# A change to a kernel

A Trainium2 kernel in raw Bass. Each change is traced through the code before it is run; then its result is given, and at the end why.

## The inputs

From the reference program:

~~~python
kernel_name = 'mk_adaln_d1_jaxref_r4_cf851a'
_drawn_inputs = setup_inputs
def setup_inputs(seed: int=0):
    np.random.seed(seed)
    _w = jnp.asarray
    def _L0_attn_setup():
        import jax, jax.numpy as jnp
        import numpy as np
        B, SQ, H = (2, 512, 512)
        NH = 16
        HN = H // NH
        key = jax.random.key(seed)
        ks = jax.random.split(key, 6)
        query = jax.random.normal(ks[0], (B, SQ, H), dtype=jnp.float32)
        k_in = jax.random.normal(ks[1], (B, SQ, H), dtype=jnp.float32)
        v_in = jax.random.normal(ks[2], (B, SQ, H), dtype=jnp.float32)
        Wqkv = jax.random.normal(ks[3], (3 * H, H), dtype=jnp.float32) * (1.0 / np.sqrt(H))
        Wproj = jax.random.normal(ks[4], (H, H), dtype=jnp.float32) * (1.0 / np.sqrt(H))
        bproj = jnp.zeros((H,), dtype=jnp.float32)
        return {'query': query, 'key': k_in, 'value': v_in, 'Wqkv': Wqkv, 'Wproj': Wproj, 'bproj': bproj}
    _L0_attn_in = _L0_attn_setup()
    def _L0_ffn_setup():
        import jax, jax.numpy as jnp
        import numpy as np
        B, S, D, H = (4, 512, 512, 2048)
        def fwht(x):
            orig_shape = x.shape
            n = orig_shape[-1]
            x = x.reshape(-1, n)
            h = 1
            while h < n:
                xb = x.reshape(-1, n // (2 * h), 2, h)
                a = xb[:, :, 0, :]
                b = xb[:, :, 1, :]
                x = jnp.stack([a + b, a - b], axis=2).reshape(-1, n)
                h *= 2
            scale = jnp.asarray(1.0 / np.sqrt(n), dtype=x.dtype)
            return (x * scale).reshape(orig_shape)
        key = jax.random.key(seed)
        kx, k1, k2, k3 = jax.random.split(key, 4)
        x = jax.random.normal(kx, (B, S, D), dtype=jnp.float32)
        W1 = jax.random.normal(k1, (H, D), dtype=jnp.float32) * (1.0 / np.sqrt(D))
        W2 = jax.random.normal(k2, (D, H), dtype=jnp.float32) * (1.0 / np.sqrt(H))
        W3 = jax.random.normal(k3, (H, D), dtype=jnp.float32) * (1.0 / np.sqrt(D))
        return {'x': x, 'W1': W1, 'W2': W2, 'W3': W3}
    _L0_ffn_in = _L0_ffn_setup()
    _L0_c = _w((lambda *s: np.random.randn(*s).astype(np.float32) * 0.05)(2, 512))
    _L0_wmod = _w((lambda *s: np.random.randn(*s).astype(np.float32) * 0.05)(512, 6 * 512) * 512 ** (-0.5))
    _d = {'L0_attn_query': _L0_attn_in['query'], 'L0_attn_key': _L0_attn_in['key'], 'L0_attn_value': _L0_attn_in['value'], 'L0_attn_Wqkv': _L0_attn_in['Wqkv'], 'L0_attn_Wproj': _L0_attn_in['Wproj'], 'L0_attn_bproj': _L0_attn_in['bproj'], 'L0_ffn_W1': _L0_ffn_in['W1'], 'L0_ffn_W2': _L0_ffn_in['W2'], 'L0_ffn_W3': _L0_ffn_in['W3'], 'L0_c': _L0_c, 'L0_wmod': _L0_wmod}
    _x0 = _d['L0_attn_query']
    _d['L0_attn_query'] = jax.random.normal(jax.random.fold_in(jax.random.key(seed), 1), (2, 2048, 512), dtype=_x0.dtype)
    del _x0
    return _d
def setup_inputs(seed=0):
    import zlib
    import numpy as np
    out = dict(_drawn_inputs(seed))
    spreads = {'L0_attn_bproj': (0.0, 1.191)}
    factors = {'L0_attn_Wqkv': 3.951, 'L0_attn_Wproj': 3.93}
    for name, (base, spread) in spreads.items():
        noise = np.random.default_rng([zlib.crc32(name.encode()), seed]).standard_normal(out[name].shape)
        drawn = base * np.exp(spread * noise) if base else spread * noise
        out[name] = jnp.asarray(drawn.astype(out[name].dtype))
    for name, factor in factors.items():
        out[name] = (out[name] * factor).astype(out[name].dtype)
    return out
~~~

## The kernel

This version passes the check below. Parts that the changes do not touch are left out, as marked.

~~~python
from contextlib import ExitStack
import concourse.bass as bass
from concourse import mybir
ALU = mybir.AluOpType
ACT = mybir.ActivationFunctionType
X = mybir.AxisListType.X
F32 = mybir.dt.float32
F32R = mybir.dt.float32r
P = 128
B, S, D = 2, 2048, 512
NH, HD = 16, 32
HID = 2048
DC = D // P
HC = HID // P
TK = 4
TOK = TK * P
ST = S // TOK
TILES = B * ST
HEADS = B * NH
KT = S // P
QJ = S // TOK
EPS = 1e-5
HI, LO = 0, 1
# ... lines 24 to 29 left out
    last = None
# ... lines 31 to 38 left out
def prepare(nc, ins, keep, scratch):
    ident, wqk, wv, wp, shift, scale1 = (keep[k] for k in ("ident", "wqk", "wv", "wp", "shift", "scale1"))
    NAT, FULL, OB, BANKS, PIECES, STAGES = 4, 4, 4, 6, 4, 4
# ... lines 42 to 49 left out
    def act_reads(n):
        kind, _, c = jobs[n]
        return {"w2": 1 - c % 2, "rows": 2, "turn": len(SHIFTS), "had": 1 - c % 2}[kind]
    def dve_reads(n):
        kind, _, c = jobs[n]
# ... lines 55 to 59 left out
    with ExitStack() as ctx:
        def sb(name, shape, dt=F32):
            return ctx.enter_context(nc.sbuf_tensor(name, shape, dt))
        def sem(name):
            return ctx.enter_context(nc.semaphore(name))
# ... lines 65 to 80 left out
        ps = ctx.enter_context(nc.psum_tensor("ps_prep", [P, BANKS, D], F32))
# ... lines 82 to 110 left out
        with nc.Block() as block:
            @block.sync
            def _(sp):
# ... lines 114 to 117 left out
                def load_rows(m):
# ... lines 119 to 123 left out
                    else:
                        src = ins["wqkv"].rearrange("(j h t d) n -> j t h d n", h=TK, t=3, d=HD)
# ... lines 126 to 136 left out
                sp.dma_start(bpb[:, :], ins["bproj"].partition_broadcast(2 * HD)).then_inc(const_in, 16)
# ... lines 138 to 196 left out
            def _(act):
                for n in range(0, HC, 2):
                    act.wait_ge(job_pe, n + 1)
                    act.activation(w2a[:, n, :], ps[:, n % BANKS, :], ACT.Copy).then_inc(job_act, 1)
# ... lines 201 to 203 left out
                for r, n in enumerate(row_jobs):
                    src = ps[:, n % BANKS, :]
                    act.wait_ge(job_pe, n + 1)
                    act.activation(target(n)[HI], by_chunk(src), ACT.Copy).then_inc(job_act, 1)
                    if r >= FULL:
                        act.wait_ge(row_low, r - FULL + 1)
                    act.activation(full[:, r % FULL, :], src, ACT.Copy).then_inc(job_act, 1)
                act.wait_ge(mod_mm, DC)
                act.activation(mod[:, :], pmod[:, 0, :], ACT.Copy).then_inc(mod_read, 1)
                act.activation(graw[:, :], pmod[0:2 * HD, 1, :], ACT.Copy).then_inc(mod_read, 1)
                act.wait_ge(job_pe, turn_job + 1)
                for g, x in enumerate(SHIFTS):
                    src = by_chunk(ps[:, turn_job % BANKS, :])[:, :, g * HD:g * HD + B]
                    scale = x in (CA, CB)
                    dst = (scale1 if scale else shift)[:, x, :].rearrange("p (c b) -> p c b", b=B)
                    if scale:
                        act.activation(dst, src, ACT.Identity, bias=one[:, 0:1]).then_inc(job_act, 1)
                    else:
                        act.activation(dst, src, ACT.Copy).then_inc(job_act, 1)
# ... lines 223 to 228 left out
            def _(dve):
# ... lines 230 to 234 left out
                def butterfly(m):
                    stage, minus = m // 2, m % 2
                    h = 1 << stage
                    src, dst = (w2a[:, :, :].rearrange("p c n -> p (c n)"), w2b[:, :])
                    if stage % 2:
                        src, dst = dst, src
                    src = src.rearrange("p (n t w) -> p t n w", t=2, w=h * D)
                    dst = dst.rearrange("p (n t w) -> p t n w", t=2, w=h * D)
                    if m:
                        dve.wait_ge(fly, m)
                    dve.tensor_tensor(dst[:, minus], src[:, 0], src[:, 1],
                                      ALU.subtract if minus else ALU.add).then_inc(fly, 1)
# ... lines 247 to 263 left out
                dve.tensor_tensor(gbias[:, :], gain[:, :], bpb[:, :], ALU.mult).then_inc(gains_done, 1)
                for j in range(1, HC, 2):
                    transformed(dve, j)
                    dve.tensor_scalar(ob[:, j % OB, :], ps[:, (first_had + j) % BANKS, :], HID ** -0.5, None,
                                      ALU.mult).then_inc(job_dve, 1)
# ... lines 269 to 292 left out
def norm_stats(dve, chain, rooted, t, x, st, mv, dev, rstd, nmr):
    base = LINKS * t
    for k in range(TK):
        last = dve.bn_stats(st[:, k, :], x[:, k, :])
# ... lines 297 to 300 left out
        last = dve.bn_aggr(mv[:, k, :], st[:, k, :])
    last.then_inc(chain, 1)
    dve.wait_ge(chain, base + 2)
    dve.tensor_scalar(dev, mv[:, :, 1], EPS, None, ALU.add).then_inc(chain, 1)
# ... lines 305 to 308 left out
def project_qkv(nc, ins, keep, scratch):
    ident, wqk, wv, shift, scale1 = (keep[k] for k in ("ident", "wqk", "wv", "shift", "scale1"))
# ... lines 311 to 315 left out
    BANKS = 4
    OB = 4
    with ExitStack() as ctx:
        def sb(name, shape, dt=F32):
            return ctx.enter_context(nc.sbuf_tensor(name, shape, dt))
        def sem(name):
            return ctx.enter_context(nc.semaphore(name))
# ... lines 323 to 328 left out
        ps = ctx.enter_context(nc.psum_tensor("ps_qkv", [P, BANKS, TOK], F32))
        pt = ctx.enter_context(nc.psum_tensor("ps_ht", [P, DC, TOK], F32))
# ... lines 331 to 340 left out
        with nc.Block() as block:
            @block.sync
            def _(sp):
# ... lines 344 to 346 left out
                def store(s, b):
                    for j in range(NQK):
                        sp.wait_ge(out_lo, NJ * (2 * s + b) + j + 1)
                        dst = scratch["q" if j < 4 else "k"]
                        r0 = b * NH * HD + (j % 4) * P
                        sp.dma_start(dst[:, r0:r0 + P, bass.ds(s * TOK, TOK)].rearrange("l r n -> r l n"),
                                     raw(ob[:, j % OB, :, :])).then_inc(ob_out[j % OB], 16)
                    sp.wait_ge(out_hi, NJ * (2 * s + b + 1))
                    sp.dma_start(scratch["v"][b * NH:(b + 1) * NH, :, bass.ds(s * TK * HD, TK * HD)].rearrange(
# ... lines 356 to 368 left out
            def _(pe):
                def turn(s, b, fresh=False):
# ... lines 371 to 375 left out
                    for c in range(DC):
                        for k in range(TK):
                            last = pe.transpose(pt[:, c, k * P:(k + 1) * P], xn[:, b, k, c * P:(c + 1) * P],
                                                ident[:, :])
# ... lines 380 to 397 left out
                def tile(s, b, nxt, fresh=False):
                    for j in range(NJ):
                        results(s, b, j, fresh)
                        if j == MID and nxt:
                            turn(*nxt)
                turn(0, 0, True)
# ... lines 404 to 411 left out
            def _(act):
# ... lines 413 to 423 left out
                def high_parts(s, b, fresh=False):
# ... lines 425 to 427 left out
                    for c in range(DC):
                        act.wait_ge(turned, DC * t + c + 1)
                        act.activation(ht[:, b, HI, c, :], pt[:, c, :], ACT.Identity,
                                       bias=shift[:, SA, B * c + b:B * c + b + 1],
                                       scale=scale1[:, CA, B * c + b:B * c + b + 1]).then_inc(h_hi, 1)
                def tile(s, b, nxt, fresh=False):
                    if nxt:
                        normalise(*nxt, fresh and b == 0)
                    for j in range(NJ):
                        n = NJ * (2 * s + b) + j
                        act.wait_ge(mm, n + 1)
                        if j < NQK:
                            if not (fresh and b == 0 and j < OB):
                                act.wait_ge(ob_out[j % OB], 16 * (2 * (2 * s + b) + j // OB))
                            act.activation(ob[:, j % OB, HI, :], ps[:, j % BANKS, :], ACT.Copy).then_inc(out_hi, 1)
                        else:
                            if j == NQK and not fresh:
                                act.wait_ge(v_out[b], 16 * s)
                            act.activation(vst[:, b, :, j - NQK, :],
                                           ps[:, j % BANKS, :].rearrange("p (h d) -> p h d", h=NH),
                                           ACT.Copy).then_inc(out_hi, 1)
# ... lines 449 to 460 left out
            def _(dve):
# ... lines 462 to 468 left out
                def low_parts(s, b, fresh=False):
                    t = 2 * s + b
                    for c in range(DC):
                        dve.wait_ge(h_hi, DC * t + c + 1)
                        dve.tensor_scalar(full[:, c, :], pt[:, c, :], scale1[:, CA, B * c + b:B * c + b + 1],
                                          shift[:, SA, B * c + b:B * c + b + 1], ALU.mult,
                                          ALU.add).then_inc(h_full, 1)
                    for c in range(DC):
                        dve.wait_ge(h_full, DC * t + c + 1)
                        dve.tensor_tensor(ht[:, b, LO, c, :], full[:, c, :], ht[:, b, HI, c, :],
                                          ALU.subtract).then_inc(h_lo, 1)
                def tile(s, b, nxt, fresh=False):
                    if nxt:
                        measure(*nxt, fresh and b == 0)
                    for j in range(NJ):
                        n = NJ * (2 * s + b) + j
                        dve.wait_ge(out_hi, n + 1)
                        if j < NQK:
                            dve.tensor_tensor(ob[:, j % OB, LO, :], ps[:, j % BANKS, :], ob[:, j % OB, HI, :],
                                              ALU.subtract).then_inc(out_lo, 1)
                        else:
                            dve.wait_ge(out_lo, n)
                            dve.memset(mark[:, :], 0.0).then_inc(out_lo, 1)
                        if j == MID + 1 and nxt:
                            low_parts(*nxt)
                low_parts(0, 0)
                tile(0, 0, (0, 1), True)
                tile(0, 1, (1, 0), True)
                with dve.Fori(1, ST - 1) as s:
                    tile(s, 0, (s, 1))
                    tile(s, 1, (s + 1, 0))
                tile(ST - 1, 0, (ST - 1, 1))
                tile(ST - 1, 1, None)
SLOTS, RING = 4, 8
NM = KT * QJ
# ... lines 504 to 518 stand in the diff
        for i, k in enumerate(g):
            n += i > 0
            if k == kt:
                return n + (i == 0)
    raise ValueError(kt)
def bursts(last):
    own = [[] for _ in range(PAIRS)]
# ... lines 526 to 554 stand in the diff
        def sem(name):
            return ctx.enter_context(nc.semaphore(name))
        qst = sb("qst", [KR + 2, SLOTS, S], F32R)
# ... lines 558 to 564 stand in the diff
        recc = sb("recc", [P, 2, KT])
        mxp = sb("mxp", [P, 2, KT, QJ])
        mx = sb("mx", [P, 2, KT])
        mrow = sb("mrow", [KT, 2, P], F32R)
        ones = sb("ones", [P, HD])
# ... lines 570 to 576 stand in the diff
        scores = sem("b_scores")
        exp_done = sem("b_exp_done")
        mm_max = sem("b_mm_max")
        mx_done = sem("b_mx_done")
        mx_all = sem("b_mx_all")
        mx_turned = sem("b_mx_turned")
        m_split = sem("b_m_split")
# ... lines 584 to 589 stand in the diff
        sum_out = [sem(f"b_sum_out{i}") for i in range(2)]
        out_done = [sem(f"b_out_done{i}") for i in range(2)]
        sums_in = sem("b_sums_in")
        inverted = sem("b_inverted")
        rec_out = [sem(f"b_rec_out{i}") for i in range(2)]
        def heads(eng, step):
            for r in range(SLOTS):
                step(r, 0, r)
            with eng.Fori(1, HEADS // SLOTS - 1) as i:
                for r in range(SLOTS):
                    step(i * SLOTS + r, i, r)
            i = HEADS // SLOTS - 1
            for r in range(SLOTS):
                step(i * SLOTS + r, i, r)
        def exists(g):
# ... lines 605 to 616 stand in the diff
                def load(g, slot):
                    rows = bass.ds(g * HD, HD)
                    q, k = scratch["q"], scratch["k"]
                    for r, part in enumerate((HI, LO, HI)):
                        sp.dma_start(raw(qst[r * HD:(r + 1) * HD, slot, :]), q[part, rows, :]).then_inc(loaded[slot], 16)
                    for r, part in enumerate((HI, HI, LO)):
                        sp.dma_start(raw(kst[r * HD:(r + 1) * HD, slot, :]), k[part, rows, :]).then_inc(loaded[slot], 16)
                    sp.dma_start(v[:, slot, :, :].rearrange("p k d -> p (k d)"),
                                 scratch["v"][bass.ds(g, 1)].rearrange("o p n -> (o p) n")).then_inc(loaded[slot], 16)
                def max_row(g, slot):
                    sp.wait_ge(m_split, 2 * (g + 1))
                    for part in (HI, LO):
                        r = KR + part
                        sp.dma_start(raw(qst[r:r + 1, slot, :]).rearrange("o (t n) -> o t n", t=KT),
                                     raw(mrow[:, part, :])).then_inc(m_row, 16)
                def store_ctx(g, par, pair):
                    sp.wait_ge(ctx_read, g + 1)
                    for j in range(QJ):
                        sp.dma_start(scratch["ctx"][par, bass.ds(pair * HD, HD), j * TOK:(j + 1) * TOK],
                                     ctxo[j * HD:(j + 1) * HD, par, :]).then_inc(out_done[par], 16)
                def store_sum(g, par):
                    sp.wait_ge(sum_read, g + 1)
                    sp.dma_start(scratch["sum"][bass.ds(g, 1), :].rearrange("o (j n) -> (o j) n", j=QJ),
                                 sumo[0:P:HD, par, :]).then_inc(sum_out[par], 16)
                def fetch_sum(g, par, nth):
                    sp.wait_ge(sum_out[par], 16 * nth)
                    sp.dma_start(sumc[:, par, :], scratch["sum"][bass.ds(g, 1), :].rearrange(
                        "o (p n) -> (o p) n", p=P)).then_inc(sums_in, 16)
                def store_rec(g, par):
                    sp.wait_ge(inverted, g + 1)
                    sp.dma_start(scratch["rec"][bass.ds(g, 1), :].rearrange("o (p n) -> (o p) n", p=P),
                                 recc[:, par, :]).then_inc(rec_out[par], 16)
                def step(g, i, r):
                    par = (r - 1) % 2
                    if exists(g - 1):
                        if exists(g + 3):
# ... lines 653 to 672 stand in the diff
                sp.wait_ge(rec_out[0], 16 * HEADS // 2)
                sp.wait_ge(rec_out[1], 16 * (HEADS // 2 - 1))
            @block.tensor
            def _(pe):
                def maximum(h, slot, u, bank):
                    qt, kc = u // QJ, u % QJ
                    pe.matmul(pmax[:, bank, :], qst[0:KR, slot, qt * P:(qt + 1) * P],
# ... lines 680 to 705 stand in the diff
                    kt, j = n // QJ, n % QJ
                    if n == 0:
                        pe.wait_ge(m_row, 32 * (g + 1))
                    if n >= ER:
                        pe.wait_ge(exp_done, NM * g + n - ER + 1)
                    elif exists(g - 1):
                        pe.wait_ge(exp_done, NM * g + (0 if r == 0 else n - ER + 1))
                    pe.matmul(pexp[:, score_bank(r, n), :], kst[:, r, kt * P:(kt + 1) * P],
                              qst[:, r, j * TOK:(j + 1) * TOK], start=True, stop=True).then_inc(scores, 1)
                def weigh(g, slot, kt):
                    pe.wait_ge(exp_done, NM * g + QJ * (kt + 1))
                    if kt == 0 and exists(g - 1):
                        pe.wait_ge(ctx_read, g)
                    for j in range(QJ):
# ... lines 720 to 745 stand in the diff
                        pe.wait_ge(loaded[(r + 1) % SLOTS], LOADS * (i + 1 + (r + 1) // SLOTS))
                    for b in range(PAIRS):
                        if b == PAIRS - EARLY // 8 and exists(g + 2):
                            pe.wait_ge(loaded[(r + 2) % SLOTS], LOADS * (i + 1 + (r + 2) // SLOTS))
                        m = q = 8 * b
                        for x in ORDER:
                            if x == "M":
                                ahead(g, r, m)
                                m += 1
                            else:
# ... lines 756 to 762 stand in the diff
                    if u >= MR:
                        pe.wait_ge(mx_done, u - MR + 1)
                    maximum(0, 0, u, u % MR)
                for n in range(NM):
                    if n == NM - EARLY:
                        pe.wait_ge(loaded[1], LOADS)
                    ahead(-1, -1, n)
# ... lines 770 to 776 stand in the diff
                    kt, j = n // QJ, n % QJ
                    if j == 0:
# ... lines 779 to 786 stand in the diff
                    act.activation(prob[:, kt % RING, j * TOK:(j + 1) * TOK], pexp[:, score_bank(r, n), :],
                                   ACT.Exp, scale=SCALE).then_inc(exp_done, 1)
                def read_ctx(g, i, r):
                    par = r % 2
                    if exists(g - 2):
                        act.wait_ge(out_done[par], OUTS * (2 * i + r // 2))
                    act.wait_ge(pv_done, KT * (g + 1))
                    act.activation(ctxo[:, par, :], pctx[:, :], ACT.Copy).then_inc(ctx_read, 1)
                def read_sum(g, i, r):
                    par = r % 2
# ... lines 797 to 806 stand in the diff
                            exp(g, r, n)
                        if exists(g - 1):
# ... lines 809 to 815 stand in the diff
                read_sum(LAST, HEADS // SLOTS - 1, SLOTS - 1)
            @block.vector
            def _(dve):
                dve.memset(ones[:, :], 1.0).then_inc(ones_set, 1)
                def reduce(count, u, par, bank):
                    dve.wait_ge(mm_max, count)
                    dve.tensor_reduce(mxp[:, par, u // QJ, u % QJ:u % QJ + 1], pmax[:, bank, :], X,
                                      ALU.max).then_inc(mx_done, 1)
                def rows_max(h, par):
                    dve.wait_ge(mx_done, NM * (h + 1))
                    dve.tensor_reduce(mx[:, par, :], mxp[:, par, :, :], X, ALU.max).then_inc(mx_all, 1)
                def split_max(h):
# ... lines 828 to 836 stand in the diff
                    dve.wait_ge(sums_in, 16 * (g + 1))
                    if exists(g - 2):
                        dve.wait_ge(rec_out[par], 16 * (2 * i + r // 2))
# ... lines 840 to 853 stand in the diff
                            split_max(g + 1)
                for u in range(EARLY):
# ... lines 856 to 878 stand in the diff
    with ExitStack() as ctx:
        def sb(name, shape, dt=F32):
            return ctx.enter_context(nc.sbuf_tensor(name, shape, dt))
        def sem(name):
            return ctx.enter_context(nc.semaphore(name))
        gains = sb("gains", [P, 2, B, D])
        cin = sb("cin", [P, 2, DC, TOK])
        rb = sb("rb", [P, 2, DC, TOK])
        cs = sb("cs", [P, 2, 2, DC, TOK], F32R)
        xin = sb("xin2", [P, 2, TK, D])
        x2 = sb("x2", [P, 2, TK, D])
        xn = sb("xn2", [P, 2, TK, D])
        h2 = sb("h2", [P, 2, DC, TOK])
        st = sb("st2", [P, TK, 6])
        mv = sb("mv2", [P, TK, 2])
        dev = sb("dev2", [P, TK])
        rstd = sb("rstd2", [P, 2, TK])
        nmr = sb("nmr2", [P, 2, TK])
        sums = sb("sums2", [P, KT])
        recs = sb("recs2", [P, KT])
        po = ctx.enter_context(nc.psum_tensor("po", [P, TK, D], F32))
        pt = ctx.enter_context(nc.psum_tensor("pt2", [P, DC, TOK], F32))
# ... lines 901 to 924 left out
        with nc.Block() as block:
            @block.sync
            def _(sp):
                def load_ctx(t):
# ... lines 929 to 931 left out
                    sp.dma_start(cin[:, t % 2, :, :], scratch["ctx"][b].rearrange("(c p) n -> p c n", p=P)[
                        :, :, s * TOK:(s + 1) * TOK]).then_inc(ctx_in[t % 2], 16)
                def load_rec(t):
# ... lines 935 to 939 left out
                    for c in range(DC):
                        for i in range(TK):
                            g = B * (c * TK + i) + b
                            sp.dma_start(rb[i * HD:(i + 1) * HD, t % 2, c, :],
                                         scratch["rec"][g, s * TOK:(s + 1) * TOK].partition_broadcast(HD)
# ... lines 945 to 961 left out
                sp.dma_start(sums[:, :], scratch["sum"][HEADS - 1, :].rearrange("(p n) -> p n", p=P)).then_inc(sums_in, 16)
# ... lines 963 to 969 left out
                sp.dma_start(scratch["rec"][HEADS - 1, :].rearrange("(p n) -> p n", p=P), recs[:, :]).then_inc(rec_out, 16)
# ... lines 971 to 985 left out
            def _(pe):
# ... lines 987 to 994 left out
                def turn(t):
# ... lines 996 to 998 left out
                    for c in range(DC):
                        for k in range(TK):
                            last = pe.transpose(pt[:, c, k * P:(k + 1) * P], xn[:, t % 2, k, c * P:(c + 1) * P], ident[:, :])
# ... lines 1002 to 1004 left out
                for t in range(2, TILES):
                    project(t)
                    turn(t - 2)
                turn(TILES - 2)
                turn(TILES - 1)
            @block.gpsimd
            def _(pool):
                def scale_ctx(t):
                    pool.wait_ge(ctx_in[t % 2], 16 * (t // 2 + 1))
                    pool.wait_ge(rec_in[t % 2], 4 * RECS * (t // 2 + 1))
                    for c in range(DC):
                        pool.tensor_tensor(cin[:, t % 2, c, :], cin[:, t % 2, c, :], rb[:, t % 2, c, :],
                                           ALU.mult).then_inc(c_scaled, 1)
                def bias(t):
                    pool.wait_ge(x_in[t % 2], 16 * (t // 2 + 1))
                    for k in range(TK):
                        pool.tensor_tensor(xin[:, t % 2, k, :], xin[:, t % 2, k, :], gains[:, 1, t // ST, :],
                                           ALU.add).then_inc(x_bias, 1)
# ... lines 1023 to 1030 left out
            def _(act):
                def ctx_high(t):
                    if t >= 2:
                        act.wait_ge(mm, TK * (t - 1))
                    for c in range(DC):
                        act.wait_ge(c_scaled, DC * t + c + 1)
                        act.activation(cs[:, t % 2, HI, c, :], cin[:, t % 2, c, :], ACT.Copy).then_inc(c_hi, 1)
# ... lines 1038 to 1065 left out
            def _(dve):
# ... lines 1067 to 1071 left out
                def residual(t):
# ... lines 1073 to 1075 left out
                    for k in range(TK):
                        dve.wait_ge(mm, TK * t + k + 1)
                        dve.tensor_tensor(x2[:, t % 2, k, :], po[:, k, :], gains[:, 0, t // ST, :],
                                          ALU.mult).then_inc(scaled, 1)
                    for k in range(TK):
                        dve.wait_ge(scaled, TK * t + k + 1)
                        dve.wait_ge(x_bias, TK * t + k + 1)
                        dve.tensor_tensor(x2[:, t % 2, k, :], x2[:, t % 2, k, :], xin[:, t % 2, k, :],
                                          ALU.add).then_inc(resid, 1)
# ... lines 1085 to 1096 left out
def feed_forward(nc, ins, keep, scratch, out):
    ident = keep["ident"]
    SPLIT_AT = 11
    W2R = 4
    with ExitStack() as ctx:
        def sb(name, shape, dt=F32):
            return ctx.enter_context(nc.sbuf_tensor(name, shape, dt))
        def sem(name):
            return ctx.enter_context(nc.semaphore(name))
# ... lines 1106 to 1140 left out
        with nc.Block() as block:
            @block.sync
            def _(sp):
# ... lines 1144 to 1149 left out
                def load_w2(n, h, fresh=False):
                    if not fresh:
                        sp.wait_ge(down, n - W2R + 1)
                    sp.dma_start(raw(w2[:, h % W2R, LO, :]), scratch["w2"][h]).then_inc(w2_in[h % W2R], 16)
# ... lines 1154 to 1203 left out
            def _(pe):
                def up(t, s, b, h, fresh=False):
# ... lines 1206 to 1365 left out
def program(nc, x, wqkv, wproj, bproj, w1, w2, w3, c, wmod, identity, hadamard, out):
    ins = dict(x=x, wqkv=wqkv, wproj=wproj, bproj=bproj, w1=w1, w2=w2, w3=w3, c=c, wmod=wmod,
               identity=identity, hadamard=hadamard)
    def dram(name, shape, dt=F32):
        return nc.dram_tensor(name, shape, dt, kind="Internal").ap()
# ... lines 1371 to 1382 left out
    with ExitStack() as whole:
        keep = {}
        def sb(stack, name, shape, dt=F32):
            keep[name] = stack.enter_context(nc.sbuf_tensor(name, shape, dt))
        sb(whole, "ident", [P, P])
        with ExitStack() as most:
# ... lines 1389 to 1391 left out
            with ExitStack() as early:
# ... lines 1393 to 1400 left out
                keep["x_in"] = [early.enter_context(nc.semaphore(f"a_x_in{i}")) for i in range(2)]
                for name in ("chain", "rooted", "stats"):
                    keep[name] = early.enter_context(nc.semaphore("a_" + name))
# ... lines 1404 to 1410 left out
def kernel(**inputs):
# ... lines 1412 to 1421 left out
    for name, a in given:
        a = _np.ascontiguousarray(a)
        arrays[f"in_{name}_dram"] = a
        args.append(nc.dram_tensor(f"in_{name}_dram", a.shape, _mybir.dt.from_np(a.dtype), kind="ExternalInput").ap())
# ... lines 1426 to 1429 left out
~~~

## The check

Each version is built for the chip and then run in the instruction-level simulator with its race detector on. The run must end, and the outputs must be finite and agree with the reference within bounds. A version can fail by a data race, a semaphore race, a deadlock, NaN or inf, wrong values, a read of memory that it has not written, or a refusal by the build. The simulator fills memory that was never written with NaN and refuses most reads of bytes that still belong to an earlier tile. The race detector takes semaphore waits and drains, with what follows from them, as order. Queue order serves between TensorE's matmuls and transposes, except in the row-tile case below; on another engine it does not order a compute instruction's write after an earlier compute instruction's read, whatever the distance. It also counts as data races, when nothing orders them, two engines on one PSUM bank and 32-partition quadrant, reads included; two matmuls from different row tiles of one tiling mode into one bank and quadrant; and two Pool instructions in which different Q7 cores both read or both write the same 16 partitions, the cores being counted from each operand's start partition. A wait on an engine's compute instruction covers its earlier compute instructions. Most reads of SBUF or PSUM bytes last written under another tensor's name are refused, padding included.

## Change 1, to the kernel above

~~~diff
--- before.py
+++ after.py
@@ -504,15 +504,19 @@
 PAIRS = KT // 2
 EARLY = 16
 ORDER = "MqMqMqMqMqMqqMqM"
-POOLED = ((0, 1, 2, 3), (5, 6, 7, 8), (10, 11, 12, 13, 14))
-BARE = (4, 9, 15)
-UNITS = (4, "a", 9, "b", 15, "c")
-UNITS_LAST = (4, "a", 9, "b", 10, 11, 12, 13, 14, 15)
-GROUP = {"a": 0, "b": 1, "c": 2}
+POOLED = ((0, 1, 2, 3), (5, 6, 7, 8), (11, 12, 13, 15))
+CARRIED = (4, 9, 10, 14)
+MERGES = 6
 ADDS = sum(len(g) - 1 for g in POOLED)
-TURN_AFTER = 48
-TURN_BANK = 1
+TURN_AFTER, UNIT_AFTER = 48, 55
 INVERT_AT = 44
+RING_ORDER = []
+for _n in range(NM):
+    RING_ORDER.append(_n)
+    if _n == TURN_AFTER:
+        RING_ORDER.append("turn")
+    if _n == UNIT_AFTER:
+        RING_ORDER.append("unit")
 def adds_until(kt):
     n = 0
     for g in POOLED:
@@ -526,29 +530,22 @@
     late = [[] for _ in range(PAIRS)]
     for kt in range(KT):
         b = kt // 2 + 1
-        (own[b] if b < PAIRS else late[b - PAIRS]).append(("weigh", kt))
-    if last:
-        for kt in (4, 9, 10, 11, 12, 13):
-            own[kt // 2 + 1].append(("unit", kt))
-        own[4].append(("unit", "a"))
-        own[6].insert(2, ("unit", "b"))
-        late[0] += [("unit", 14), ("unit", 15)]
-    else:
-        own[3].append(("unit", 4))
-        own[4].append(("unit", "a"))
-        own[5].append(("unit", 9))
-        own[6].append(("unit", "b"))
-        late[0].append(("unit", 15))
-        late[2].append(("unit", "c"))
+        to = own[b] if b < PAIRS else late[b - PAIRS]
+        to.append(("weigh", kt))
+        if last:
+            to.append(("add up", kt))
+    if not last:
+        late[UNIT_AFTER // 8].append(("unit", 0))
     return own, late
 def attend(nc, keep, scratch):
     ident = keep["ident"]
     KR = 3 * HD
-    MR, ER = 3, 3
+    MR, ER = 4, 3
     SCALE = HD ** -0.5
     LOADS = 16 * 7
     OUTS = 16 * QJ
     LAST = HEADS - 1
+    LAST_BANK = (RING_ORDER.index("unit") + 1) % MR
     with ExitStack() as ctx:
         def sb(name, shape, dt=F32):
             return ctx.enter_context(nc.sbuf_tensor(name, shape, dt))
@@ -558,7 +555,7 @@
         kst = sb("kst", [KR + 2, SLOTS, S], F32R)
         v = sb("v", [P, SLOTS, KT, HD])
         prob = sb("prob", [P, RING, S])
-        gsum = sb("gsum", [P, len(POOLED), S])
+        gsum = sb("gsum", [P, 5, S])
         ctxo = sb("ctxo", [P, 2, TOK])
         sumo = sb("sumo", [P, 2, TOK])
         sumc = sb("sumc", [P, 2, KT])
@@ -570,7 +567,6 @@
         pexp = ctx.enter_context(nc.psum_tensor("pexp", [P, ER, TOK], F32))
         pmax = ctx.enter_context(nc.psum_tensor("pmax", [P, MR, TOK], F32))
         pctx = ctx.enter_context(nc.psum_tensor("pctx", [P, TOK], F32))
-        psums = ctx.enter_context(nc.psum_tensor("psums", [P, TOK], F32))
         ones_set = sem("b_ones_set")
         stack_ones = sem("b_stack_ones")
         loaded = [sem(f"b_loaded{i}") for i in range(SLOTS)]
@@ -584,6 +580,8 @@
         m_row = sem("b_m_row")
         pv_done = sem("b_pv_done")
         unit_done = sem("b_unit_done")
+        last_added = sem("b_last_added")
+        merged = [sem(f"b_merged{i}") for i in range(MERGES)]
         add_done = sem("b_add_done")
         ctx_read = sem("b_ctx_read")
         sum_read = sem("b_sum_read")
@@ -605,12 +603,16 @@
             return not isinstance(g, int) or 0 <= g < HEADS
         def is_last(g):
             return isinstance(g, int) and g == LAST
-        def unit_index(g, what):
-            return (UNITS_LAST if is_last(g) else UNITS).index(what)
         def score_bank(r, n):
             return (n + r * (NM % ER)) % ER
-        def max_bank(n):
-            return (n + (n > TURN_AFTER)) % MR
+        def ring_bank(what):
+            return RING_ORDER.index(what) % MR
+        def first_sum(r):
+            return gsum[:, r % 2, :]
+        def second_sum(r):
+            return gsum[:, 2 + r % 2, :]
+        def third_sum():
+            return gsum[:, 4, :]
         with nc.Block() as block:
             @block.sync
             def _(sp):
@@ -653,20 +655,24 @@
                             sp.wait_ge(pv_done, KT * g)
                             load(g + 3, (r + 3) % SLOTS)
                         store_ctx(g - 1, par, i * 2 + (r - 1) // 2)
-                        store_sum(g - 1, par)
-                        fetch_sum(g - 1, par, i * 2 + (r - 1) // 2 + 1)
                     else:
                         load(g + 3, (r + 3) % SLOTS)
+                    if exists(g - 2):
+                        fetch_sum(g - 2, r % 2, i * 2 + (r - 2) // 2 + 1)
                     if exists(g + 1):
                         max_row(g + 1, (r + 1) % SLOTS)
+                    if exists(g - 2):
+                        store_rec(g - 2, r % 2)
                     if exists(g - 1):
-                        store_rec(g - 1, par)
+                        store_sum(g - 1, par)
                 for g in range(3):
                     load(g, g)
                 max_row(0, 0)
                 heads(sp, step)
+                fetch_sum(LAST - 1, (LAST - 1) % 2, HEADS // 2)
                 store_ctx(LAST, LAST % 2, HEADS // 2 - 1)
                 store_sum(LAST, LAST % 2)
+                store_rec(LAST - 1, (LAST - 1) % 2)
                 for par in range(2):
                     sp.wait_ge(out_done[par], OUTS * HEADS // 2)
                     sp.wait_ge(sum_out[par], 16 * HEADS // 2)
@@ -680,26 +686,31 @@
                               kst[0:KR, slot, kc * TOK:(kc + 1) * TOK], start=True, stop=True).then_inc(mm_max, 1)
                 def turn_max(h, par):
                     pe.wait_ge(mx_all, h + 1)
-                    pe.transpose(pmax[0:KT, TURN_BANK, 0:P], mx[:, par, :], ident[:, :]).then_inc(mx_turned, 1)
-                def max_free(g, n):
+                    pe.transpose(pmax[0:KT, ring_bank("turn"), 0:P], mx[:, par, :], ident[:, :]).then_inc(mx_turned, 1)
+                def ring_free(g, what):
                     first = NM * g + NM + EARLY
-                    if n == 0 and isinstance(g, int) and g < 0:
-                        pe.wait_ge(mx_done, first)
-                    elif n in (0, 1, TURN_AFTER + 2):
-                        pe.wait_ge(mx_done, first + n - 1)
-                    elif n == TURN_AFTER + MR:
-                        pe.wait_ge(m_split, 2 * (g + 2))
+                    at = RING_ORDER.index(what)
+                    if at >= MR:
+                        before = RING_ORDER[at - MR]
+                        if before == "turn":
+                            pe.wait_ge(m_split, 2 * (g + 2))
+                        elif before == "unit":
+                            if exists(g - 1):
+                                pe.wait_ge(sum_read, g)
+                        else:
+                            pe.wait_ge(mx_done, first + before + 1)
                     else:
-                        pe.wait_ge(mx_done, first + n - 2)
+                        last = max(p for p in range(len(RING_ORDER)) if p % MR == at)
+                        pe.wait_ge(mx_done, first - NM + RING_ORDER[last] + 1)
                 def ahead(g, r, n):
                     u = EARLY + n
                     if u < NM:
                         if exists(g + 1):
-                            max_free(g, n)
-                            maximum(g + 1, (r + 1) % SLOTS, u, max_bank(n))
+                            ring_free(g, n)
+                            maximum(g + 1, (r + 1) % SLOTS, u, ring_bank(n))
                     elif exists(g + 2):
-                        max_free(g, n)
-                        maximum(g + 2, (r + 2) % SLOTS, u - NM, max_bank(n))
+                        ring_free(g, n)
+                        maximum(g + 2, (r + 2) % SLOTS, u - NM, ring_bank(n))
                     if n == TURN_AFTER and exists(g + 1):
                         turn_max(g + 1, (r + 1) % 2)
                 def score(g, r, n):
@@ -720,26 +731,29 @@
                         last = pe.matmul(pctx[j * HD:(j + 1) * HD, :], v[:, slot, kt, :],
                                          prob[:, kt % RING, j * TOK:(j + 1) * TOK], start=(kt == 0), stop=(kt == KT - 1))
                     last.then_inc(pv_done, 1)
-                def unit(g, what):
-                    n, count = unit_index(g, what), len(UNITS_LAST if is_last(g) else UNITS)
-                    if n == 0 and exists(g - 1):
-                        pe.wait_ge(sum_read, g)
-                    if what in GROUP:
-                        k = GROUP[what]
-                        pe.wait_ge(add_done, ADDS * g + adds_until(POOLED[k][-1]))
-                        src = gsum[:, k, :]
-                    else:
-                        src = prob[:, what % RING, :]
+                def unit(g, r):
+                    if exists(g + 2):
+                        ring_free(g + 1, "unit")
+                    pe.wait_ge(merged[5], 16 * (g + 1))
                     for j in range(QJ):
-                        last = pe.matmul(psums[j * HD:(j + 1) * HD, :], ones[:, :], src[:, j * TOK:(j + 1) * TOK],
-                                         start=(n == 0), stop=(n == count - 1))
+                        last = pe.matmul(pmax[j * HD:(j + 1) * HD, ring_bank("unit"), :], ones[:, :],
+                                         first_sum(r)[:, j * TOK:(j + 1) * TOK], start=True, stop=True)
                     last.then_inc(unit_done, 1)
-                def burst(g, slot, things):
-                    for kind, what in sorted(things, key=lambda x: x[1] == "c", reverse=True):
+                def add_up(kt):
+                    if kt == 0:
+                        pe.wait_ge(mx_done, NM * HEADS)
+                    for j in range(QJ):
+                        last = pe.matmul(pmax[j * HD:(j + 1) * HD, LAST_BANK, :], ones[:, :],
+                                         prob[:, kt % RING, j * TOK:(j + 1) * TOK], start=(kt == 0), stop=(kt == KT - 1))
+                    last.then_inc(last_added, 1)
+                def burst(g, r, things):
+                    for kind, what in things:
                         if kind == "weigh":
-                            weigh(g, slot, what)
+                            weigh(g, r % SLOTS, what)
+                        elif kind == "unit":
+                            unit(g, r)
                         else:
-                            unit(g, what)
+                            add_up(what)
                 def step(g, i, r):
                     own, late = bursts(is_last(g))[0], bursts(False)[1]
                     if exists(g + 1):
@@ -756,7 +770,7 @@
                                 score(g, r, q)
                                 q += 1
                         if late[b] and exists(g - 1):
-                            burst(g - 1, (r - 1) % SLOTS, late[b])
+                            burst(g - 1, r - 1, late[b])
                         burst(g, r, own[b])
                 pe.wait_ge(loaded[0], LOADS)
                 for u in range(EARLY):
@@ -770,7 +784,7 @@
                 pe.wait_ge(ones_set, 1)
                 pe.wait_ge(stack_ones, 1)
                 heads(pe, step)
-                burst(LAST, LAST % SLOTS, bursts(True)[1][0])
+                burst(LAST, SLOTS - 1, bursts(True)[1][0])
             @block.scalar
             def _(act):
                 def exp(g, r, n):
@@ -779,8 +793,10 @@
                         back, old = (0, kt - RING) if kt >= RING else (1, kt + RING)
                         if exists(g - back):
                             act.wait_ge(pv_done, KT * g + kt - RING + 1)
-                            if old in BARE or (is_last(g) and not back and old not in POOLED[0] + POOLED[1]):
-                                act.wait_ge(unit_done, len(UNITS) * g - len(UNITS) * back + unit_index(g - back, old) + 1)
+                            if is_last(g) and not back:
+                                act.wait_ge(last_added, old + 1)
+                            elif old in CARRIED:
+                                act.wait_ge(merged[CARRIED.index(old)], 16 * (g - back + 1))
                             else:
                                 act.wait_ge(add_done, ADDS * g - ADDS * back + adds_until(old))
                     act.wait_ge(scores, NM * g + n + 1)
@@ -797,10 +813,11 @@
                     if exists(g - 2):
                         act.wait_ge(sum_out[par], 16 * (2 * i + r // 2))
                     if is_last(g):
-                        act.wait_ge(unit_done, len(UNITS) * g + len(UNITS_LAST))
+                        act.wait_ge(last_added, KT)
+                        act.activation(sumo[:, par, :], pmax[:, LAST_BANK, :], ACT.Copy).then_inc(sum_read, 1)
                     else:
-                        act.wait_ge(unit_done, len(UNITS) * (g + 1))
-                    act.activation(sumo[:, par, :], psums[:, :], ACT.Copy).then_inc(sum_read, 1)
+                        act.wait_ge(unit_done, g + 1)
+                        act.activation(sumo[:, par, :], pmax[:, ring_bank("unit"), :], ACT.Copy).then_inc(sum_read, 1)
                 def step(g, i, r):
                     for b in range(PAIRS):
                         for n in range(8 * b, 8 * b + 8):
@@ -809,7 +826,7 @@
                             back = (i, r - 1) if r else (i - 1, SLOTS - 1)
                             if b == 0:
                                 read_ctx(g - 1, *back)
-                            if b == 2:
+                            if b == UNIT_AFTER // 8:
                                 read_sum(g - 1, *back)
                 heads(act, step)
                 read_ctx(LAST, HEADS // SLOTS - 1, SLOTS - 1)
@@ -828,9 +845,9 @@
                     dve.wait_ge(mx_turned, h + 1)
                     if exists(h - 1):
                         dve.wait_ge(m_row, 32 * h)
-                    dve.tensor_scalar(mrow[:, HI, :], pmax[0:KT, TURN_BANK, 0:P], -1.0, None, ALU.mult).then_inc(m_split, 1)
+                    dve.tensor_scalar(mrow[:, HI, :], pmax[0:KT, ring_bank("turn"), 0:P], -1.0, None, ALU.mult).then_inc(m_split, 1)
                     dve.wait_ge(m_split, 2 * h + 1)
-                    dve.scalar_tensor_tensor(out=mrow[:, LO, :], in0=pmax[0:KT, TURN_BANK, 0:P], scalar=-1.0,
+                    dve.scalar_tensor_tensor(out=mrow[:, LO, :], in0=pmax[0:KT, ring_bank("turn"), 0:P], scalar=-1.0,
                                              in1=mrow[:, HI, :], op0=ALU.mult, op1=ALU.subtract).then_inc(m_split, 1)
                 def invert(g, i, r):
                     par = r % 2
@@ -840,14 +857,14 @@
                     dve.reciprocal(recc[:, par, :], sumc[:, par, :]).then_inc(inverted, 1)
                 def step(g, i, r):
                     for n in range(NM):
-                        if n == INVERT_AT and exists(g - 1):
-                            invert(g - 1, *((i, r - 1) if r else (i - 1, SLOTS - 1)))
+                        if n == INVERT_AT and exists(g - 2):
+                            invert(g - 2, *((i, r - 2) if r >= 2 else (i - 1, r + 2)))
                         u = EARLY + n
                         if u < NM:
                             if exists(g + 1):
-                                reduce(NM * g + NM + u + 1, u, (r + 1) % 2, max_bank(n))
+                                reduce(NM * g + NM + u + 1, u, (r + 1) % 2, ring_bank(n))
                         elif exists(g + 2):
-                            reduce(NM * g + NM + u + 1, u - NM, r % 2, max_bank(n))
+                            reduce(NM * g + NM + u + 1, u - NM, r % 2, ring_bank(n))
                         if u == NM - 1 and exists(g + 1):
                             rows_max(g + 1, (r + 1) % 2)
                         if n == TURN_AFTER and exists(g + 1):
@@ -856,23 +873,63 @@
                     reduce(u + 1, u, 0, u % MR)
                 step(-1, 0, -1)
                 heads(dve, step)
+                invert(LAST - 1, HEADS // SLOTS - 1, SLOTS - 2)
             @block.gpsimd
             def _(pool):
+                def exp_ready(g, kt):
+                    pool.wait_ge(exp_done, NM * g + QJ * (kt + 1))
+                def add(g, dst, k, m):
+                    kt = POOLED[k][m]
+                    exp_ready(g, kt)
+                    if m > 1:
+                        pool.wait_ge(add_done, ADDS * g + adds_until(kt) - 1)
+                    a = prob[:, POOLED[k][0] % RING, :] if m == 1 else dst
+                    pool.tensor_tensor(dst, a, prob[:, kt % RING, :], ALU.add).then_inc(add_done, 1)
+                def carry(g, dst, kt):
+                    exp_ready(g, kt)
+                    pool.dma_start(dst, prob[:, kt % RING, :], accum_op=ALU.add).then_inc(merged[CARRIED.index(kt)], 16)
+                def merge(dst, src, i):
+                    pool.dma_start(dst, src, accum_op=ALU.add).then_inc(merged[i], 16)
+                def join_second(g):
+                    pool.wait_ge(merged[3], 16 * (g + 1))
+                    pool.wait_ge(merged[1], 16 * (g + 1))
+                    merge(first_sum(g), second_sum(g), 4)
+                def join_third(g):
+                    pool.wait_ge(merged[4], 16 * (g + 1))
+                    pool.wait_ge(add_done, ADDS * (g + 1))
+                    merge(first_sum(g), third_sum(), 5)
                 def head(g):
-                    n = 0
-                    for k, grp in enumerate(POOLED[:2] if is_last(g) else POOLED):
-                        dst = gsum[:, k, :]
-                        if exists(g - 1):
-                            pool.wait_ge(unit_done, len(UNITS) * g - len(UNITS) + UNITS.index("abc"[k]) + 1)
-                        for m, kt in enumerate(grp[1:]):
-                            pool.wait_ge(exp_done, NM * g + QJ * (kt + 1))
-                            a = prob[:, grp[0] % RING, :] if m == 0 else dst
-                            if m:
-                                pool.wait_ge(add_done, ADDS * g + n)
-                            pool.tensor_tensor(dst, a, prob[:, kt % RING, :], ALU.add).then_inc(add_done, 1)
-                            n += 1
+                    if g >= 2:
+                        pool.wait_ge(unit_done, g - 1)
+                    add(g, first_sum(g), 0, 1)
+                    if g:
+                        join_second(g - 1)
+                    add(g, first_sum(g), 0, 2)
+                    add(g, first_sum(g), 0, 3)
+                    if g:
+                        join_third(g - 1)
+                    pool.wait_ge(add_done, ADDS * g + adds_until(POOLED[0][-1]))
+                    carry(g, first_sum(g), 4)
+                    if g >= 2:
+                        pool.wait_ge(merged[4], 16 * (g - 1))
+                    for m in (1, 2, 3):
+                        add(g, second_sum(g), 1, m)
+                    pool.wait_ge(add_done, ADDS * g + adds_until(POOLED[1][-1]))
+                    carry(g, second_sum(g), 9)
+                    pool.wait_ge(merged[0], 16 * (g + 1))
+                    carry(g, first_sum(g), 10)
+                    if g:
+                        pool.wait_ge(merged[5], 16 * g)
+                    add(g, third_sum(), 2, 1)
+                    add(g, third_sum(), 2, 2)
+                    pool.wait_ge(merged[2], 16 * (g + 1))
+                    carry(g, first_sum(g), 14)
+                    add(g, third_sum(), 2, 3)
                 pool.memset(kst[KR:KR + 2, :, :].bitcast(F32), 1.0).then_inc(stack_ones, 1)
-                heads(pool, lambda g, i, r: head(g))
+                for g in range(LAST):
+                    head(g)
+                join_second(LAST - 1)
+                join_third(LAST - 1)
 def project_out(nc, ins, keep, scratch):
     ident, wp, shift, scale1 = (keep[k] for k in ("ident", "wp", "shift", "scale1"))
     RECS = 16 * DC
~~~

### Trace

1. The diff in order.
- Constants: groups `(0..3)`, `(5..8)`, `(11,12,13,15)`; `CARRIED = (4, 9, 10, 14)` go by accumulating DMA. `RING_ORDER` lists 64 maxima plus "turn" and "unit".
- `bursts`: one late "unit" for ordinary heads, "add up" per kt for the last head.
- `MR` 3 to 4; `psums` dropped; `gsum` 3 to 5 planes; semaphores `last_added` and `merged[0..5]` added.
- SP: `fetch_sum` and `store_rec` moved one head later.
- PE: `ring_free`, `unit` and `add_up` replace `max_free` and the old units.
- ACT: slot-release waits and `read_sum` (now at block 6) rewritten.
- DVE: `invert` one head later, ring banks renamed.
- Pool: adds plus accumulating DMAs, unrolled over heads 0..30, then two last joins.

2. Space. PSUM: `pexp` 3 + `pmax` 4 + `pctx` 1 = 8 banks, exactly full. SBUF per partition: qst, kst 32768 each; v 8192; prob 65536; gsum 40960; ctxo, sumo 4096 each; sumc, recc, mx, ones 128 each; mxp 512; mrow 1024. That is 190,464 bytes. About 208 KiB is usable, leaving about 22,400 for `ident` (512) and the kept tensors. The shapes at lines 1389 to 1391 are left out, so this closes only as far as it can be formed.

3. Operand legality. `pool.dma_start(..., accum_op=ALU.add)` is issued from GpSimd; the Trainium skill's DMA page allows accumulation on SWDGE only. Source and destination are fp32 SBUF. Pool's adds touch SBUF only. `unit` writes `pmax[j*HD:(j+1)*HD]`, four column tiles, as the old unit did.

4. Ring positions. n = 0..48 sit at 0..48, "turn" at 49, n = 49..55 at 50..56, "unit" at 57, n = 56..63 at 58..65. Banks are position % 4: turn 1, unit 57 % 4 = 1. `ORDER` has 8 M and 8 q, so after block 6 PE has issued n = 48..55, and `late[6]` then runs the unit. Issue order agrees with the ring.

5. Ring wrap. Positions 62..65 lie in banks 2, 3, 0, 1 and hold n = 60..63. At step g, n = 0 waits `first - 64 + 63`, n = 1 waits `first - 64 + 64`, n = 2 asks for 61 and n = 3 for 62. At g = -1 these are 15, 16, 13, 14, while banks 2 and 3 held u = 14 and 15. Is n = 2 short? PE already passed mx_done >= 16 at n = 1, so u = 15's reduce is covered.

6. Turn and position 61. `turn_max` waits `mx_all`, which follows mx_done NM*(h+1), covering n = 45 in bank 1. n = 52 at position 53 waits `m_split, 2*(g+2)`, so the split's reads are over. n = 59 at 61 waits sum_read >= g. In step 0 that wait is absent, but n = 58 has already waited for n = 55's reduce, which is later than n = 52's.

7. Pool's chain, head g.
- First sum: unit_done g-1 frees it, then adds, then carry 4 after add_done, carry 10 after `merged[0]`, carry 14 after `merged[2]`.
- Joins: second waits `merged[3]` and `merged[1]`; third waits `merged[4]` and all adds. Every accumulate on one buffer waits for the earlier one's 16, as the DMA page requires.
- Reuse: second sum waits `merged[4]` at 16*(g-1); third waits `merged[5]` at 16*g.
- Prob release: exp waits the carried tile's `merged`, otherwise `add_done`.
These waits close the new accumulating accesses.

8. SP and DVE delay. At step g, `fetch_sum(g-2)` needs sum_out from the store at the end of SP step g-1, fed by ACT's `read_sum(g-2)` at block 6 of step g-1. `invert(g-2)` is at n = 44, before the split at n = 48 on which `max_row(g+1)` depends, and `store_rec` comes after `max_row`. No circle appears there.

9. `unit` in a middle trip. In step g it is called for head g-1: `ring_free((g-1)+1, "unit")`, at = 57, `RING_ORDER[53]` = 52, so it waits `mx_done >= first + 53`, with first = 64g + 80. DVE's reduce for n = 52 in step g brings the count to first + 53. With g = 1 that is 197, reached.

10. The ends. Does that reduce exist whenever the guard lets the wait through? The guard is `if exists(g + 2)` with g the unit's head. In step 30 (LAST - 1) the unit's head is 29, and 29 + 2 = 31 exists, so the wait is emitted: first = 64*30 + 64 + 16 = 2000, target 2053.

11. How far does mx_done go? `reduce` runs 16 times early; steps -1..29 give 31 * 64 = 1984; step 30 gives only u < NM, n = 0..47, since head g+2 = 32 does not exist: 48. Total 16 + 1984 + 48 = 2048. Step 31 gives none. `add_up` uses the same total: `pe.wait_ge(mx_done, NM * HEADS)` = 2048. Maxima n = 48..63, including n = 52, are absent in step 30, so 2053 never arrives.

12. Could the call be skipped? Heads 28..31 are Python integers in the unrolled tail (i = 7), so `exists` is exact. `late` is `bursts(False)[1]` in every step, and `exists(29)` holds. No printed line other than `reduce` increments `mx_done`. PE therefore stops after block 6 of step 30; ACT's `read_sum(29)` waits unit_done 30, SP's store follows it, and block 7's scores are never issued.

13. Remaining places: `add_up` writes bank (57 + 1) % 4 = 2 after all reduces, and ACT reads it after `last_added` 16. These are sound but not completed, as PE is stuck earlier.

14. Weighing. The ring, the accumulating DMAs and the delayed reciprocal hold in the printed lines. The certain fault is the 2053 target against a final count of 2048, on every schedule. The forecast is a hang in the next-to-last head of attention.

Verdict before the run: it deadlocks (chance of passing: 3 in 100).

### Result

The version deadlocked.

~~~text
DeadlockException: Deadlock detected!
simulate(): machine quiescent with 6 timeline(s) still parked — deadlock:
  The program has branches, so an instruction said to be still to come may never run.
  Core 0: PE is stuck at I-8360 (EventSemaphore, just before kernel.py:739): b_mx_done (Sem156) is 2048 and must be >= 2053. Everything found on this core that adds to it has run; DVE I-13654 (TensorReduce, kernel.py:839) is the last in program order.
  Core 0: ACT is stuck at I-11233 (Activation, kernel.py:820): b_unit_done (Sem162) is 29 and must be >= 30. PE I-8364 (Matmult, kernel.py:739) would add 1, but comes 4 instructions after I-8360, where PE is stuck; 1 more instruction would add to it.
  Core 0: SP is stuck at I-3358 (DMACopy, kernel.py:641): b_sum_read (Sem172) is 29 and must be >= 30. ACT I-11233 (Activation, kernel.py:820) would add 1, but ACT is stuck at it; 2 more instructions would add to it.
  Core 0: PL is stuck at I-15051 (DMACopy, kernel.py:890): b_exp_done (Sem154) is 1976 and must be >= 1980. ACT I-11237 (Activation, kernel.py:803) would add 1, but comes 2 instructions after I-11233, where ACT is stuck; 71 more instructions would add to it.
  Core 0: DVE is stuck at I-13663 (EventSemaphore, just before kernel.py:857): b_sums_in (Sem177) is 464 and must be >= 480. SP I-3365 (DMACopy, kernel.py:645) would add 16, but comes 5 instructions after I-3358, where SP is stuck; 1 more instruction would add to it.
~~~

## Trying a fix

Steps 10 and 11 found it: PE stands at `b_mx_done` 2048 against 2053, in `unit(29)`. ACT, SP, PL and DVE follow. In step 30 bank 1 was last used by the turned maxima, so this unit must wait for `m_split` 64 instead; merely dropping the wait would leave DVE's reads unordered.

~~~diff
--- before.py
+++ after.py
@@ -733,6 +733,8 @@
                     last.then_inc(pv_done, 1)
                 def unit(g, r):
-                    if exists(g + 2):
+                    if exists(g + 3):
                         ring_free(g + 1, "unit")
+                    elif exists(g + 2):
+                        pe.wait_ge(m_split, 2 * (g + 3))
                     pe.wait_ge(merged[5], 16 * (g + 1))
                     for j in range(QJ):
~~~

`unit(29)` now waits for 64, which DVE reaches at n = 48 of step 30. `unit(30)` needs no ring wait, since exponentials already awaited follow ACT's `read_sum(29)`. The last joins supply `merged[5]` 496, and the delayed fetch, inversion and store counts close at the ends. The remaining risk is in what the hang hid: head 31's sums in bank 2, later stages, or the values. Chance of passing: 88 in 100.

The patched version passed the check.

The run confirms the cause and shows that heads 30 and 31, the last joins and the later stages pass with the change otherwise in place; the patched version was not run on a chip. The patch cures the fault. Units of heads 0 to 28 keep their waits, head 29 gets the wait that its bank needs, and head 30 still gets none. It gives up no part of the change, and the printed lines show no other place to mend.

## Why change 1 failed

The deciding rule comes from the code: a wait above the semaphore's final count never passes. The Trainium skill's page on debugging hangs lists an unsatisfiable semaphore wait as a cause, so a chip would hang too (not run). Before the change, `max_free` was called only inside the guards of `ahead` that also issue the maximum, and the units had `psums`, a bank outside the ring, freed by `sum_read`.

The trace in hindsight. Steps 10 and 11 decided it, and the message confirms both the target and the final count. Step 12's chain through ACT and SP is confirmed as well: `exp_done` 1976 is 64 * 30 + 56, so ACT stopped after block 6's exps, and PE is parked at the unit's wait, which it reaches before block 7's scores. Recounting gives the same 190,464 bytes, banks 1 and 2, and step 9's 197 for g = 1. Step 2 left its sum open because the kept shapes are not printed; that the version was built and run settles that the kernel fits. The accumulating DMAs, the ring wrap and the delayed reciprocal of steps 5 to 8 stand unchanged in the patched version, so the check accepts them. Step 13's last-head `add_up` was not reached in the failing run, and the patched version runs it unchanged.

To carry over. When a ring-slot wait is computed from a later head's work, evaluate its target for the last heads and compare it with the number of increments actually issued; the guard must test the head that makes those increments.
